# A change to a kernel

A Trainium2 kernel in Tile. Each change is traced through the code before it is run; then its result is given, and at the end why.

## The inputs

The reference program's inputs, by name, type and shape:

~~~text
x: float32 [4, 128, 64, 64]
L0_conv_Wq: float32 [128, 128]
L0_conv_bq: float32 [128]
L0_conv_Wk: float32 [128, 128]
L0_conv_bk: float32 [128]
L0_conv_Wv: float32 [128, 128]
L0_conv_bv: float32 [128]
L1_conv_weightsxx: float32 [64, 64, 5]
L1_conv_weightsidentity: float32 [64, 64, 6]
L1_conv_XhatXhat: float32 [128, 128, 5, 5]
L1_conv_identity: float32 [128, 128, 1, 1]
L1_conv_indsxx: int32 [5, 5]
L1_conv_indsidentity: int32 [5, 5]
L2_conv_Wx: float32 [128, 128]
L2_conv_bx: float32 [128]
L2_conv_Wp: float32 [128, 128]
L2_conv_bp: float32 [128]
L2_conv_f_conv_w: float32 [64, 4]
L2_conv_f_conv_b: float32 [64]
L2_conv_f_Wd: float32 [64, 64]
L2_conv_f_bd: float32 [64]
L2_conv_f_WB: float32 [64, 64]
L2_conv_f_WC: float32 [64, 64]
L2_conv_f_Alog: float32 [64, 64]
L2_conv_f_D: float32 [64]
L2_conv_r_conv_w: float32 [64, 4]
L2_conv_r_conv_b: float32 [64]
L2_conv_r_Wd: float32 [64, 64]
L2_conv_r_bd: float32 [64]
L2_conv_r_WB: float32 [64, 64]
L2_conv_r_WC: float32 [64, 64]
L2_conv_r_Alog: float32 [64, 64]
L2_conv_r_D: float32 [64]
L3_conv_offset_w1: float32 [128, 128, 3, 3]
L3_conv_offset_b1: float32 [128]
L3_conv_offset_w2: float32 [18, 128, 1, 1]
L3_conv_offset_b2: float32 [18]
L3_conv_main_w: float32 [128, 128, 3, 3]
L3_conv_main_b: float32 [128]
~~~

## The kernel

This version passes the check below. Parts that the changes do not touch are left out, as marked.

~~~python
from contextlib import ExitStack
from itertools import chain
import concourse.bass as bass
import concourse.tile as tile
from concourse import mybir
from concourse._compat import with_exitstack
from concourse.masks import make_identity
F32 = mybir.dt.float32
I32 = mybir.dt.int32
AF = mybir.ActivationFunctionType
ALU = mybir.AluOpType
AX = mybir.AxisListType
PSUM = bass.MemoryType.PSUM
DRAM = bass.MemoryType.DRAM
P = 128
GROUPS = 32
GN_EPS = 1e-5
CH = 1024
MM = 512
HALF = P // 2
PAD = 2
Z_LOW, Z_HIGH = 1e-25, 1e25
PRODUCT, HOP, SLOT, PACE, ENDPACE, AHEAD = 0.86, 1.7, 0.7, 2.8, 1.5, 4
BQ, BK, BX, BP, CONVB, BD, DSKIP, MAINB, CONVW, ALOG = 0, 1, 2, 3, 4, 5, 6, 7, 8, 12
# ... lines 25 to 41 left out
):
    nc = tc.nc
    B, C, H, W = x.shape
    L = H * W
    NCH = L // CH
    NST = vecs.shape[1] - ALOG
    KC = 4
    SG, NI = 32, P // 32
    NTAP = xhat.shape[1]
    HP, WP = H + 2 * PAD, W + 2 * PAD
    NJT = L // P
    NM = L // MM
    TPM = MM // P
    RPM = MM // W
    scale = float(C) ** -0.5
    xf = x.rearrange("b c h w -> b c (h w)")
    of = out.rearrange("b c h w -> b c (h w)")
    const = ctx.enter_context(tc.tile_pool(name="const", bufs=1))
    small = ctx.enter_context(tc.tile_pool(name="small", bufs=2))
    dram = ctx.enter_context(tc.tile_pool(name="dram", bufs=2, space=DRAM))
    ps = ctx.enter_context(tc.tile_pool(name="ps", bufs=1, space=PSUM))
    pools, ready = {}, set()
    more = None
    def bank(tag, name):
        return pools.get(tag, ps).tile([P, MM], F32, tag=tag, name=name)
    vec = const.tile([P, ALOG + NST], F32, name="vec")
    nc.scalar.dma_start(vec, vecs)
    wv = const.tile([P, C], F32, name="wv")
    nc.scalar.dma_start(wv, mats[:, 2, :])
    lower = ExitStack()
    pools["big"] = lower.enter_context(tc.tile_pool(name="big", bufs=1))
    pools["bg"] = lower.enter_context(tc.tile_pool(name="bg", bufs=2))
    setup = ExitStack()
    early = setup.enter_context(tc.tile_pool(name="early", bufs=1))
    wm = early.tile([P, 4, C], F32, name="wm")
    nc.scalar.dma_start(wm, mats[:, :4, :])
    wback = const.tile([P, 2, C], F32, name="wback")
# ... lines 79 to 81 left out
    ident = const.tile([P, P], F32, name="ident")
    make_identity(nc, ident)
    ones = const.tile([P, P], F32, name="ones")
    nc.gpsimd.memset(ones, 1.0)
    mhalf = const.tile([P, 1], F32, name="mhalf")
    nc.gpsimd.memset(mhalf, -0.5)
    gcols = const.tile([P, 2, 32], F32, name="gcols")
    nc.gpsimd.memset(gcols, 0.0)
    gsz = C // GROUPS
    def col(i):
        return vec[:, i : i + 1]
    ssm_sb = early.tile([P, 3, HALF], F32, name="ssm_sb")
    nc.scalar.dma_start(ssm_sb, ssm)
    bdiag = const.tile([P, 3, C], F32, name="bdiag")
# ... lines 96 to 99 left out
    NK, NQ = P // SG, NST // NI
    a_neg = const.tile([P, NK * NQ], F32, name="a_neg")
    every = early.tile([P, NK, NQ, NI], F32, name="every")
# ... lines 103 to 108 left out
    sel = const.tile([P, SG], F32, name="sel")
    skip = const.tile([P, P], F32, name="skip")
    wqk = const.tile([P, C], F32, name="wqk")
    bqk = const.tile([P, 1], F32, name="bqk")
    bv_c = const.tile([P, 1], F32, name="bv_c")
    nc.scalar.dma_start(bv_c, bv.rearrange("o c -> c o"))
    with tc.tile_pool(name="qk", bufs=1) as tmp:
        wt = tmp.tile([P, 2, C], F32, name="wt")
# ... lines 117 to 126 left out
    zall = const.tile([P, B * NJT], F32, name="zall")
    zsel = const.tile([P, 1], F32, name="zsel")
    nc.vector.tensor_reduce(zsel, ident[:, 0:P:32], AX.X, ALU.add)
    wtap = const.tile([P, KC, C], F32, name="wtap")
    edge = const.tile([P, KC - 1], F32, name="edge")
    cbias = small.tile([P, 1], F32, tag="cbias", bufs=1, name="cbias")
    hbias = const.tile([P, 1], F32, name="hbias")
    def scan_constants():
# ... lines 135 to 150 left out
        mine = early.tile([P, NI], F32, name="mine")
# ... lines 152 to 167 left out
    SUM12, SUM34, HSUM, HDIF = 5, 6, 7, 8
    LSUM, LDIF = 9, 12
    cs = const.tile([P, 15, C], F32, name="cs")
    m3 = cs[:, : main_w.shape[1], :]
    kept = dram.tile([P, NTAP, C], F32, tag="kept", bufs=1, name="kept")
    kept_sums = dram.tile([P, 10, C], F32, tag="kept_s", bufs=1, name="kept_sums")
    def build_conv_weights(tmp, cw):
        taps5 = cw
        xx_sb = tmp.tile([P, NTAP, C], F32, name="xx_sb")
        nc.sync.dma_start(xx_sb, xhat)
        id_sb = tmp.tile([P, C], F32, name="id_sb")
        nc.sync.dma_start(id_sb, identity)
        picked = tmp.tile([P, 2, NTAP, C // 2], F32, name="picked")
        for n, (which, table, inds) in enumerate((("xx", wxx, indsxx), ("id", wid, indsid))):
# ... lines 182 to 185 left out
            tab = tmp.tile([P, nr, oc], F32, name=f"tab{which}")
            nc.sync.dma_start(tab, table)
            ii = tmp.tile([P, NTAP], I32, name=f"ii{which}")
            nc.sync.dma_start(ii, inds.to_broadcast([P, NTAP]))
            fi = tmp.tile([P, NTAP], F32, name=f"fi{which}")
            nc.vector.tensor_copy(fi, ii)
            ng = tmp.tile([P, NTAP], F32, name=f"ng{which}")
# ... lines 193 to 195 left out
            for r in range(nr):
                hit = tmp.tile([P, NTAP], F32, name=f"hit{which}{r}")
# ... lines 198 to 207 left out
            def every(ap):
                return ap.rearrange("p k (o t) -> p k o t", t=2)[:, :NTAP, :, t]
# ... lines 210 to 222 left out
    ASIZE, VSIZE = HP * (W + PAD) + PAD, (H + 2) * (W + 2) + PAD
    def large(n, name):
        return pools["big"].tile([P, ASIZE], F32, tag=f"A{n % 2}", name=name)
    shared = {}
    def exchange(b):
        if b not in shared:
            shared[b] = shared.get(b - 1)
            if shared[b] is None:
                shared[b] = pools["big"].tile([P, L], F32, tag="xt", name="exchange")
        return shared[b]
    NRING = 8
    gn_work = const.tile([P, 2, 2 * 32], F32, name="gn_work")
    gn_sums = const.tile([P, 2, 32 // gsz], F32, name="gn_sums")
    def stats_tile(name):
        return small.tile([P, NM, 6], F32, tag=f"gn_st{name[0]}", name=f"st_{name}")
    class Sums:
        def __init__(self, name):
            self.sums = small.tile([P, 2, NM], F32, tag=f"gn_su{name[0]}", name=f"su_{name}")
            self.away = small.tile([P, 1], F32, tag=f"gn_aw{name[0]}", name=f"aw_{name}")
            self.begun = False
        def sum(self, i):
            return self.sums[:, 0, i : i + 1]
        def squares(self, i, x, pixel):
            if not self.begun:
                nc.scalar.activation(self.away, pixel, AF.Identity, scale=-1.0)
                self.begun = True
            out = junk if len(x.shape) == 2 else junk.rearrange("p (h w) -> p h w", w=W)
            nc.scalar.activation(
                out, x, AF.Square, bias=self.away, accum_out=self.sums[:, 1, i : i + 1]
            )
        def aggregate(self):
            total = gn_sums[:, 0, 0:2]
            nc.vector.tensor_reduce(total, self.sums, AX.X, ALU.add)
            nc.vector.tensor_scalar(gcols[:, :, 0], total, 1.0 / L, None, ALU.mult)
            nc.vector.tensor_tensor(self.away, gcols[:, 0, 0:1], self.away, ALU.add)
            nc.vector.scalar_tensor_tensor(
                gcols[:, 1, 0:1], self.away, self.away, gcols[:, 1, 0:1], ALU.mult, ALU.subtract
            )
    junk = const.tile([P, MM], mybir.dt.bfloat16, name="junk")
    def group_norm(st, name):
        def tile(tag, *shape):
            return small.tile([P, *shape], F32, tag=f"gn_{tag}", name=f"{tag}_{name}")
# ... lines 265 to 269 left out
        turned, after = gn_work[:, 0], gn_work[:, 1]
# ... lines 271 to 277 left out
        total = gn_sums[:, 0]
        nc.vector.tensor_reduce(total, means, AX.X, ALU.add)
        wide = total.unsqueeze(2).to_broadcast([P, 32 // gsz, gsz])
# ... lines 281 to 284 left out
        total = gn_sums[:, 1]
        nc.vector.tensor_reduce(total, means, AX.X, ALU.add)
        wide = total.unsqueeze(2).to_broadcast([P, 32 // gsz, gsz])
# ... lines 288 to 295 left out
    def normalise(dst, src, gn):
        nc.scalar.activation(dst, src, AF.Identity, scale=gn[0], bias=gn[1])
    def attention_start(b, xn):
# ... lines 299 to 305 left out
        v = pools["big"].tile([P, VSIZE], F32, tag="V", name=f"v_{b}")
        v = v[:, : NJT * C].rearrange("p (j c) -> p j c", c=C)
        pvs = {}
        def piece(i):
            cut = bass.ts(i, L // 4)
            normalise(xn[:, cut], xn[:, cut], gn)
        def keys(i):
            tag = "saz"[i % 3] if b == 0 else "s" if i < 3 else ("s", "s2")[i % 2]
            pvs[i] = bank(tag, f"pv_{b}_{i}").rearrange("p (t c) -> p t c", c=C)
            for t in range(TPM):
                nc.tensor.matmul(
                    pvs[i][:, t, :], xn[:, bass.ts(i * TPM + t, P)], wv, start=True, stop=True
                )
        def take(i):
            nc.scalar.copy(v[:, i * TPM : (i + 1) * TPM, :], pvs.pop(i))
# ... lines 321 to 335 left out
    def attention(b, xs, xn, v, st, safe, loads):
        ring = exchange(b).rearrange("p (r m) -> p r m", m=MM)
        later = {}
        rq, acc, zp, mb = {}, {}, {}, {}
        N = NM * NJT
        def after(u, n, f, *args):
            later.setdefault(u + n, []).append((f, args))
        def queries(blk):
            pr = bank("s", f"pr_{b}_{blk}")
            nc.tensor.matmul(pr, wqk, xn[:, bass.ts(blk, MM)], start=True, stop=True)
            rq[blk] = pools["bg"].tile([P, MM], F32, tag="r", name=f"r_{b}_{blk}")
            nc.scalar.activation(rq[blk], pr, AF.Identity, bias=bqk)
        def row_max(blk):
            part = small.tile([P, TPM, NM], F32, tag="part", name=f"part_{b}_{blk}")
# ... lines 350 to 357 left out
            m = small.tile([P, TPM], F32, tag="rmax", name=f"rmax_{b}_{blk}")
# ... lines 359 to 361 left out
            mb[blk] = pools["bg"].tile([P, MM], F32, tag="w", bufs=4, name=f"mb_{b}_{blk}")
            nc.scalar.copy(mb[blk], pb)
        def spread(dst, cols):
            for t in range(TPM):
                nc.tensor.matmul(
                    dst[:, bass.ts(t, P)], cols[:, t : t + 1].to_broadcast([P, P]), ident,
                    start=True, stop=True,
                )
        def scores(u):
            blk, j = divmod(u, NJT)
            sc = bank(("s", "s2")[u % 2], f"sc_{b}_{u}")
            nc.tensor.matmul(sc, xn[:, bass.ts(j, P)], rq[blk], start=True, stop=True)
            pt = ring[:, u % NRING, :]
            if safe:
                nc.vector.tensor_tensor(pt, sc, mb[blk], ALU.subtract)
                nc.scalar.activation(pt, pt, AF.Exp)
            else:
                nc.scalar.activation(pt, sc, AF.Exp)
        def values(u):
            blk, j = divmod(u, NJT)
            if j == 0:
                acc[blk] = bank("a", f"acc_{b}_{blk}")
            nc.tensor.matmul(
                acc[blk], v[:, j, :], ring[:, u % NRING, :], start=j == 0, stop=j == NJT - 1
            )
        due = []
        def sums_due(u):
            beside = "collected" in ready
            ready.discard("collected")
            if due and due[0][1] <= u and (beside or u >= due[0][2]):
                sums(due.pop(0)[0])
                return PRODUCT
            return 0.0
        def sums(u):
            blk, j = divmod(u, NJT)
            if j == 3:
                zp[blk] = bank("z", f"zp_{b}_{blk}")
            for g in range(4):
                nc.tensor.matmul(
                    zp[blk][g * 32 : (g + 1) * 32, :], ones[:, :32],
                    ring[:, (u - 3 + g) % NRING, :], start=j == 3, stop=j == NJT - 1,
                    tile_position=(0, g * 32), skip_group_check=True,
                )
# ... lines 405 to 407 left out
        def side_sums(u):
            blk, j = divmod(u, NJT)
            eng, e = (nc.vector, nc.gpsimd)[j % 2], "dp"[j % 2]
            if j < 2:
                sides[blk, e] = fill.tile([P, MM], F32, tag=f"side{e}", name=f"side{e}_{blk}")
                eng.tensor_copy(sides[blk, e], ring[:, u % NRING, :])
            else:
                s = sides[blk, e]
                eng.tensor_tensor(s, s, ring[:, u % NRING, :], ALU.add)
        def evict_sums(blk):
            zs = None
            if not fill:
                zs = pools["bg"].tile([P, MM], F32, tag="zs", bufs=1, name=f"zs_{b}_{blk}")
                nc.scalar.copy(zs, zp.pop(blk))
            state[blk] = None, zs
        def evict(blk):
            raw = pools["bg"].tile([P, MM], F32, tag="raw", bufs=1, name=f"raw_{b}_{blk}")
            nc.scalar.copy(raw, acc.pop(blk))
            state[blk] = raw, state[blk][1]
# ... lines 427 to 439 left out
        def invert(blk):
            raw, pz = state[blk]
            z = zall[:, b * NJT + blk * TPM : b * NJT + (blk + 1) * TPM]
            nc.vector.tensor_copy(z, pz[:, :TPM])
            zr = small.tile([P, TPM], F32, tag="zr", name=f"zr_{b}_{blk}")
            nc.vector.reciprocal(zr, z)
            state[blk] = raw, zr
        def widen_out(blk):
            raw, zr = state[blk]
            pb = bank("z", f"pzb_{b}_{blk}")
            spread(pb, zr)
            state[blk] = raw, pb
        def settle(blk):
            raw, pb = state.pop(blk)
            cut = bass.ts(blk, MM)
            nc.vector.tensor_tensor(pb, raw, pb, ALU.mult)
            nc.vector.scalar_tensor_tensor(
                xs[:, cut], pb, bv_c, xs[:, cut], ALU.add, ALU.add, accum_out=st.sum(blk)
            )
            st.squares(blk, xs[:, cut], xs[:, 0:1])
# ... lines 460 to 462 left out
        HELD = 4
# ... lines 464 to 499 left out
        def taps_to(n):
            k = MM // C
            to = ring[:, n, :].rearrange("p (k c) -> p k c", c=C)
            part = kept[:, n * k : min((n + 1) * k, NTAP), :]
            if not fill and part.shape[1]:
                nc.sync.dma_start(to[:, : part.shape[1], :], part)
        values(N - 4)
        yield PRODUCT
        while due:
            sums(due.pop(0)[0])
            yield PRODUCT
        for n in range(NRING - 4):
            taps_to(n)
        if not fill:
            sums(N - 1)
            yield PRODUCT
        taps_to(NRING - 4)
        evict_sums(blk)
        values(N - 3)
        taps_to(NRING - 3)
        yield PRODUCT
        turn(blk)
        values(N - 2)
        taps_to(NRING - 2)
        yield PRODUCT
        invert(blk)
        values(N - 1)
        widen_out(blk)
        evict(blk)
        yield PRODUCT
        settle(blk)
        ready.add((b, "attended"))
        if b > 0:
            ready.add("convolving")
    def conv(b, xs, tag, st, weights, k, finish, name, residual=False):
# ... lines 535 to 537 left out
        xp = pools["big"].tile([P, size], F32, tag=tag, name=f"xp{name}_{b}")
# ... lines 539 to 542 left out
        nc.gpsimd.memset(xp[:, pad : hp - pad, wp - pad :], 0.0)
        gn = yield from group_norm(st, f"{name}{b}")
        xh = xs.rearrange("p (h w) -> p h w", w=W)
        def piece(i):
            h0, h1 = i * H // 4, (i + 1) * H // 4
            normalise(xp[:, pad + h0 : pad + h1, pad : pad + W], xh[:, h0:h1, :], gn)
        piece(0)
        yield HOP / 2
        piece(1)
        done = None
        for i in range(NM):
            if i < 2:
                piece(2 + i)
            acc = bank("saz"[i % 3], f"pc{name}_{b}_{i}")
            for t in range(k * k):
                dy, dx = divmod(t, k)
                y = i * RPM + dy
                nc.tensor.matmul(
                    acc.rearrange("p (r w) -> p r w", w=W), weights[:, t, :],
                    xp[:, y : y + RPM, dx : dx + W],
                    start=t == 0, stop=t == k * k - 1 and not residual,
                )
                if t == 2 and done is not None:
                    finish(*done)
                if t % 3 == 2:
                    yield 3 * PRODUCT
            if residual:
                nc.tensor.matmul(acc, ident, xs[:, bass.ts(i, MM)], start=False, stop=True)
            yield PRODUCT
            done = i, acc
        yield HOP
        finish(*done)
    def last_weights():
        half, above = cs[:, LSUM : LSUM + 3, :], cs[:, LDIF : LDIF + 3, :]
        nc.vector.tensor_tensor(half, m3[:, 0:3, :], m3[:, 6:9, :], ALU.add)
        nc.vector.tensor_scalar(half, half, 0.5, None, ALU.mult)
        nc.vector.scalar_tensor_tensor(above, m3[:, 3:6, :], -0.5, half, ALU.mult, ALU.add)
        nc.vector.scalar_tensor_tensor(half, m3[:, 3:6, :], 0.5, half, ALU.mult, ALU.add)
    def conv_last(b, xs, st, finish):
        CK = CH // W // 2
        xp = pools["big"].tile([P, VSIZE], F32, tag="V", name=f"xpl_{b}")
        rows = xp[:, : (H + 2) * W].rearrange("p (h w) -> p h w", w=W)
        nc.gpsimd.memset(rows[:, 0, :], 0.0)
        nc.gpsimd.memset(rows[:, H + 1, :], 0.0)
        gn = yield from group_norm(st, f"m{b}")
        xh = xs.rearrange("p (h w) -> p h w", w=W)
        def flat(t):
            return t.rearrange("p (h w) -> p h w", w=W)
        def piece(c):
            h0, h1 = 2 * CK * c + (c > 0), min(2 * CK * (c + 1) + 1, H)
            normalise(rows[:, 1 + h0 : 1 + h1, :], xh[:, h0:h1, :], gn)
        combined = {}
        def combine(c):
            d = [rows[:, 2 * CK * c + k : 2 * CK * (c + 1) + k - 1 : 2, :] for k in range(4)]
            made = []
            for eng, pairs in (
                (nc.gpsimd, ((2, 1, ALU.subtract), (3, 1, ALU.subtract))),
                (nc.vector, ((1, 2, ALU.add), (0, 2, ALU.subtract))),
            ):
                two = pools["hc"].tile([P, CH], F32, tag="hc", name=f"cb_{b}_{c}_{len(made)}")
                for n, (i, j, op) in enumerate(pairs):
                    made.append(flat(two[:, bass.ts(n, MM)]))
                    eng.tensor_tensor(made[-1], d[i], d[j], op)
            combined[c] = made
        def banks_of(c):
            if c % 2:
                return [bank(tag, f"pl{tag}_{b}_{c}") for tag in "sazy"]
            two = [
                pools["wide"].tile([P, CH], F32, tag="da", bufs=2, name=f"pl{n}_{b}_{c}")
                for n in range(2)
            ]
            return [t[:, bass.ts(h, MM)] for t in two for h in range(2)]
        def products(acc, view, w):
            for n, dx in enumerate((1, 0, 2)):
                to = slice(max(1 - dx, 0), W - max(dx - 1, 0))
                of_ = slice(max(dx - 1, 0), W - max(1 - dx, 0))
                nc.tensor.matmul(
                    flat(acc)[:, :, to], cs[:, w + dx, :], view[:, :, of_],
                    start=n == 0, stop=n == 2, skip_group_check=True,
                )
        def part(c, y):
            return xs[:, bass.ts(c, CH)].rearrange("p (h t w) -> p h t w", t=2, w=W)[:, :, y, :]
        piece(0)
# ... lines 626 to 628 left out
        for c in range(NCH):
            t_, o_, s_, e_ = banks_of(c)
            diff, odd, total, even = combined.pop(c)
            products(t_, diff, LDIF)
            products(s_, total, LSUM)
            products(e_, even, 0)
            products(o_, odd, 6)
# ... lines 636 to 638 left out
            ts_ = pools["bg"].tile([P, MM], F32, tag="w", bufs=4, name=f"t_{b}_{c}")
            nc.scalar.copy(ts_, t_)
            nc.gpsimd.tensor_tensor(part(c, 0), part(c, 0), flat(ts_), ALU.add)
            nc.gpsimd.tensor_tensor(part(c, 1), part(c, 1), flat(ts_), ALU.subtract)
            for y, own in enumerate((e_, o_)):
                nc.vector.scalar_tensor_tensor(
                    part(c, y), flat(s_), col(MAINB), part(c, y), ALU.add, ALU.add
                )
            for y, own in enumerate((e_, o_)):
                nc.vector.tensor_tensor(part(c, y), flat(own), part(c, y), ALU.add)
            finish(c)
            yield HOP
    def more_weights(cw, to):
        w = [cw[:, n * 5 : (n + 1) * 5, :] for n in range(3)]
        half, dif = to[:, 0], to[:, 1]
        nc.vector.tensor_tensor(half, w[0], w[2], ALU.add)
        yield HOP
        nc.vector.tensor_scalar(half, half, 0.5, None, ALU.mult)
        yield HOP
        nc.vector.scalar_tensor_tensor(dif, w[1], -0.5, half, ALU.mult, ALU.add)
        yield HOP
        nc.vector.scalar_tensor_tensor(half, w[1], 0.5, half, ALU.mult, ALU.add)
        yield HOP
    def conv_pairs(b, xs, tag, st, st2, lean):
        NP, CK = H // 2, CH // W // 2
        WQ = W + PAD
# ... lines 665 to 669 left out
        nc.gpsimd.memset(rows[:, PAD : HP - PAD, :PAD], 0.0)
        gn = yield from group_norm(st, f"e{b}")
        diffs = pools["big"].tile([P, VSIZE], F32, tag="V", name=f"df_{b}")
        nc.gpsimd.memset(diffs[:, 2 * (NP + 1) * WQ :], 0.0)
        def by_rows(t, n):
            return [t[:, o : o + n * WQ].rearrange("p (h w) -> p h w", w=WQ) for o in (0, PAD)]
        def piece(i):
            h0, h1 = i * H // 4, (i + 1) * H // 4
            normalise(rows[:, PAD + h0 : PAD + h1, PAD:], xh[:, h0:h1, :], gn)
        def odd(j, n):
            nc.gpsimd.tensor_tensor(
                diffs[:, j * WQ : (j + n) * WQ].rearrange("p (h w) -> p h w", w=WQ),
                rows[:, 2 * j + 1 : 2 * (j + n) : 2, :], rows[:, 2 * j + 2 : 2 * (j + n) + 1 : 2, :],
                ALU.subtract,
            )
        def even(j, n):
            at = (NP + j) * WQ
            nc.gpsimd.tensor_tensor(
                diffs[:, at : at + n * WQ].rearrange("p (h w) -> p h w", w=WQ),
                rows[:, 2 * j + 1 : 2 * (j + n) : 2, :], rows[:, 2 * j : 2 * (j + n) - 1 : 2, :],
                ALU.subtract,
            )
        wide = pools.get("fill") if not lean else None
        if wide:
            NC = NP * WQ + PAD
            combos = wide.tile([P, 3, NC], F32, tag="combos", bufs=1, name="combos")
            nc.gpsimd.memset(combos[:, :, NP * WQ :], 0.0)
            views = [by_rows(combos[:, n, :], NP) for n in range(3)]
        def combine(j, n):
            for m, (p, q, op) in enumerate(
                ((1, 2, ALU.add), (0, 2, ALU.subtract), (3, 1, ALU.subtract))
            ):
                a, b_ = (rows[:, 2 * j + r : 2 * (j + n) + r - 1 : 2, :] for r in (p, q))
                nc.vector.tensor_tensor(views[m][0][:, j : j + n, :], a, b_, op)
        def differences(i):
            last = i == 3
            if wide:
                combine(8 * i, 8)
            odd(8 * i, 8 + last)
            even(8 * i + 1, 8 + last)
        padded, differ = by_rows(xp, HP), by_rows(diffs, 2 * (NP + 1))
        def image(r, dx):
            late = dx // PAD > 0
            dx -= late * PAD
            return padded[late][:, r : r + 2 * CK - 1 : 2, dx : dx + W]
        def diff(r, dx):
            late = dx // PAD > 0
            dx -= late * PAD
            return differ[late][:, r : r + CK, dx : dx + W]
        def combo(n):
            def view(r, dx):
                late = dx // PAD > 0
                dx -= late * PAD
                return views[n][late][:, r : r + CK, dx : dx + W]
            return view
        def chunk(t, c, y):
            v = t[:, bass.ts(c, CH)].rearrange("p (h t w) -> p h t w", t=2, w=W)
            return v[:, :, y, :]
        def flat(t):
            return t.rearrange("p (h w) -> p h w", w=W)
        piece(0)
        yield HOP / 2
        piece(1)
        differences(0)
        K5 = 5
        steps, done = [], None
        taps5 = more[0] if wide else exchange(b)[:, : NTAP * C].rearrange("p (k c) -> p k c", c=C)
        def matrix(w, dx):
            if w < SUM12:
                return taps5[:, w * K5 + dx, :]
            if w < HSUM:
                return cs[:, (w - SUM12) * K5 + dx, :]
            return more[1][:, w - HSUM, dx, :]
        def add(c, y, acc):
            i = 2 * c + y
            nc.vector.scalar_tensor_tensor(
                chunk(xs, c, y), flat(acc), 1.0, chunk(xs, c, y), ALU.mult, ALU.add,
                accum_out=st2.sum(i),
            )
            st2.squares(i, chunk(xs, c, y), xs[:, 0:1])
        for c in range(L // CH):
            j = c * CK
            if c < 2:
                piece(2 + c)
            if c < 3:
                differences(c + 1)
            accs = [
                (bank("s", f"pq_{b}_{c}"), ((SUM12, image, 2 * j + 2), (SUM34, image, 2 * j + 4))),
                (bank("a", f"pe0_{b}_{c}"),
                 ((0, image, 2 * j), (1, diff, j), (3, diff, j + 1))),
                (bank("z", f"pe1_{b}_{c}"),
                 ((0, image, 2 * j + 1), (2, diff, NP + j + 1), (4, diff, NP + j + 2))),
            ]
            if wide:
                total, first, last = (combo(n) for n in range(3))
                accs = [
                    (accs[0][0], (accs[0][1][1], (HSUM, total, j))),
                    (bank("y", f"pm_{b}_{c}"), ((HDIF, diff, j),)),
                    (accs[1][0], ((0, first, j), (3, diff, j + 1))),
                    (accs[2][0], ((2, last, j), (4, diff, NP + j + 2))),
                ]
            for n, (acc, parts) in enumerate(accs):
                k, total = 0, len(parts) * K5
                for w, view, r in parts:
                    for dx in range(K5):
                        k += 1
                        nc.tensor.matmul(
                            flat(acc), matrix(w, dx), view(r, dx),
                            start=k == 1, stop=k == total and (n == 0 or not lean),
                        )
                        if k == 3 and done is not None:
                            done()
                            done = None
                        if k % 3 == 0:
                            yield 3 * PRODUCT
                if n == 0:
                    qs = pools["bg"].tile([P, MM], F32, tag="w", bufs=4, name=f"q_{b}_{c}")
                    def done(acc=acc, qs=qs, c=c):
                        nc.scalar.copy(qs, acc)
                        for y in range(0 if lean else 2):
                            nc.gpsimd.tensor_tensor(
                                chunk(xs, c, y), chunk(xs, c, y), flat(qs), ALU.add
                            )
                    yield PRODUCT
                elif wide and n == 1:
                    def done(acc=acc, c=c):
                        for y, op in enumerate((ALU.subtract, ALU.add)):
                            nc.vector.tensor_tensor(
                                chunk(xs, c, y), chunk(xs, c, y), flat(acc), op
                            )
                else:
                    if lean:
                        nc.tensor.matmul(acc, ident, qs, start=False, stop=True)
                        yield PRODUCT
                    def done(acc=acc, c=c, y=n - len(accs) + 2):
                        add(c, y, acc)
        yield HOP
        done()
        ready.add((b, "convolved"))
        ready.discard("convolving")
        while b > 0 and "wide" in pools:
            yield HOP
    def scan_prep(b, xs, st, mats4):
        bc, dd, dxd, xcd, xsd = mats4
        pad = KC - 1
        xn = pools["big"].tile([P, VSIZE], F32, tag="V", name=f"xn2_{b}")
        nc.gpsimd.memset(xn[:, :pad], 0.0)
        nc.gpsimd.memset(xn[:, pad + L : 2 * pad + L], 0.0)
        gn = yield from group_norm(st, f"s{b}")
        def piece(*chunks):
            for i in chunks:
                cut = slice(i * MM, (i + 1) * MM)
                normalise(xn[:, pad + cut.start : pad + cut.stop], xs[:, cut], gn)
            for i in {i // 2 for i in chunks if i % 2}:
                nc.sync.dma_start(xsd[:, bass.ts(i, CH)], xs[:, bass.ts(i, CH)])
        piece(0)
        piece(NM - 1)
        yield HOP
        return scan_operands(b, xn, mats4, piece)
    def scan_operands(b, xn, mats4, piece):
        bc, dd, dxd, xcd, xsd = mats4
        pad = KC - 1
        EVERY = 5
# ... lines 833 to 835 left out
        def taps(i, *ks):
            if ks[0] == 0:
                pts[i] = bank(ring["pt", i], f"pt_{b}_{i}")
            pt = pts[i]
            t = i * MM
            for k in ks:
                lo = L + 2 * pad - 1 - k - t - (MM - 1)
                views = (xn[:, t + k : t + k + MM], xn[:, lo : lo + MM][:, ::-1])
                for d, view in enumerate(views):
                    r = slice(d * HALF, (d + 1) * HALF)
                    nc.tensor.matmul(
                        pt[r, :], wtap[:, k, r], view,
                        start=k == 0, stop=k == KC - 1,
                        tile_position=(0, d * HALF), skip_group_check=True,
                    )
                    if i == 0 and k == 0:
                        nc.tensor.matmul(
                            pt[r, : pad], ident[:, r], edge, start=False, stop=False,
                            tile_position=(0, d * HALF), skip_group_check=True,
                        )
        def halves(i):
            pt = pts.pop(i)
            if b > 0:
                nc.scalar.activation(xc[:, bass.ts(i, MM)], pt, AF.Identity, scale=0.5, bias=hbias)
            else:
                nc.vector.tensor_scalar(xc[:, bass.ts(i, MM)], pt, 0.5, hbias, ALU.mult, ALU.add)
            ths[i] = pt if b > 0 else pools["bg"].tile(
                [P, MM], F32, tag="w", bufs=4, name=f"th_{b}_{i}"
            )
            nc.scalar.activation(ths[i], pt, AF.Tanh, scale=0.5, bias=hbias)
        def silu(i):
            cut = bass.ts(i, MM)
            nc.vector.scalar_tensor_tensor(
                xc[:, cut], ths.pop(i), 1.0, xc[:, cut], ALU.add, ALU.mult
            )
            if i % 2:
                c = i // 2
                nc.sync.dma_start(xcd[c], xc[:, bass.ts(c, CH)])
        def product(i, m, tag):
            pb = bank(tag, f"pb{m}_{b}_{i}")
            nc.tensor.matmul(pb, bdiag[:, m, :], xc[:, bass.ts(i, MM)], start=True, stop=True)
            return pb
        def row(i, m):
            bs = pools["bg"].tile([P, MM], F32, tag="w", bufs=4, name=f"bs{m}_{b}_{i}")
            (nc.scalar.copy if m == 1 or b > 0 else nc.vector.tensor_copy)(bs, pbs.pop((i, m)))
            c, h = divmod(i, CH // MM)
            nc.sync.dma_start(bc[m - 1][c][:, bass.ts(h, MM)], bs)
        def softplus(i):
            pz = pzs[i]
            nc.scalar.activation(delta[:, bass.ts(i, MM)], pz, AF.Relu, bias=col(BD))
            nc.scalar.activation(pz, pz, AF.Abs, bias=col(BD))
        def digits(i):
            cut = bass.ts(i, MM)
            pz, u = pzs.pop(i), us[i]
            nc.vector.scalar_tensor_tensor(pz, u, 1.0, pz, ALU.subtract, ALU.subtract)
            nc.vector.tensor_tensor(delta[:, cut], delta[:, cut], pz, ALU.subtract)
        def join(c):
            for i in range(c * CH // MM, (c + 1) * CH // MM):
                cut = bass.ts(i, MM)
                eng = nc.vector if b > 0 and c >= NCH // 2 else nc.gpsimd
                eng.tensor_tensor(delta[:, cut], delta[:, cut], us.pop(i), ALU.add)
            nc.sync.dma_start(dd[c], delta[:, bass.ts(c, CH)])
        def drives(c):
            cut = bass.ts(c, CH)
            nc.gpsimd.tensor_tensor(xc[:, cut], delta[:, cut], xc[:, cut], ALU.mult)
            nc.sync.dma_start(dxd[c], xc[:, cut])
        def delta_product(i):
            pzs[i] = product(i, 0, ring["pz", i])
        def row_product(i, m):
            pbs[i, m] = product(i, m, "a")
        def exp(i):
            nc.scalar.activation(pzs[i], pzs[i], AF.Exp, scale=-1.0)
            tag = ("r", "r", "raw", "zs")[i % 4]
            us[i] = pools["bg"].tile(
                [P, MM], F32, tag=tag, bufs=2 if tag == "r" else 1, name=f"u1_{b}_{i}"
            )
            nc.scalar.activation(us[i], pzs[i], AF.Identity, bias=ones[:, 0:1])
        def logs(i, j):
            for n in range(i, j):
                nc.scalar.activation(us[n], us[n], AF.Ln)
# ... lines 916 to 918 left out
        slots = {}
        def at(slot, f, *args):
            slots.setdefault(slot, []).append((f, args))
# ... lines 922 to 935 left out
        PER = CH // MM
# ... lines 937 to 958 left out
    KG = NK // 2
    TICKS = NCH * 2 * NQ * KG
    def scan_core(mats4, ynds, before, widen, result):
# ... lines 962 to 964 left out
        ]
        rows, rep, dbs, hcs, hold, yacc, xcs, last = {}, {}, {}, {}, {}, {}, {}, {}
        das = {}
        pooled = {}
        def to_pool(i):
            if i not in pooled:
                n = i % 5
                pooled[i] = (
                    i % 3 == 2 if "wide" in pools
                    else n == 1 if "drives" in ready
                    else n % 2 == 0 if "operands" in ready else n % 2 == 1
                )
            return pooled[i]
        def at(i):
            b, c, d, q, g = ticks[i]
            n = (d * KG + g) * NQ + q
            return slice(n, n + 1)
        def load(i):
            b, c, d, q, g = ticks[i]
            (bmat, cmat), dd, dxd, xcd, _ = mats4[b]
            if q == 0:
                assert (b, "operands", c) in ready
                for name, src in (("de", dd), ("dx", dxd)):
                    t = pools["rep"].tile([P, CH], F32, tag=name, name=f"{name}_{b}_{c}_{d}_{g}")
# ... lines 989 to 992 left out
            if g == 0:
                for name, src in (("b", bmat), ("c", cmat)):
                    t = pools["rows"].tile([P, CH], F32, tag=name, name=f"{name}r_{b}_{c}_{d}_{q}")
# ... lines 996 to 998 left out
            if d == 0 and q == NQ - 2 and g == 0:
                xcs[b, c] = pools["rows"].tile([P, CH], F32, tag="xc", bufs=1, name=f"xcr_{b}_{c}")
                nc.sync.dma_start(xcs[b, c], xcd[c])
        def decay(i, h):
            b, c, d, q, g = ticks[i]
            if h == 0:
                das[i] = []
            elif "wide" in pools:
                return
            size = CH if "wide" in pools else MM
            pool = pools.get("wide") or pools["s2"]
            da = pool.tile([P, size], F32, tag="da", bufs=2 if size == CH else 3, name=f"da_{i}_{h}")
            das[i].append(da)
# ... lines 1012 to 1014 left out
        def drive(i):
            b, c, d, q, g = ticks[i]
            dbs[i] = pools["rows"].tile([P, CH], F32, tag="db", name=f"db_{i}")
            nc.gpsimd.tensor_tensor(dbs[i], rep["dx", b, c, d, g], rows["b", b, c, d, q], ALU.mult)
        def recur(i):
            b, c, d, q, g = ticks[i]
            hc = pools["hc"].tile([P, CH], F32, tag="hc", name=f"hc_{i}")
            db, before = dbs.pop(i), 0.0 if c == 0 else last[b][:, at(i)]
            size = CH // len(das[i])
            for n, da in enumerate(das.pop(i)):
                cut = bass.ts(n, size)
                h = hc[:, cut] if to_pool(i) else da
                nc.vector.tensor_tensor_scan(h, da, db[:, cut], before, ALU.mult, ALU.add)
                before = h[:, size - 1 : size]
                if not to_pool(i):
                    nc.vector.tensor_tensor(
                        hc[:, cut], h, rows["c", b, c, d, q][:, cut], ALU.mult
                    )
            hcs[i], hold[i] = hc, before
        def keep(i):
            b, c, d, q, g = ticks[i]
            if i not in hold:
                return
            end = hold.pop(i)
            if b not in last:
                last[b] = small.tile([P, NK * NQ], F32, tag="last", name=f"last_{b}")
            if c + 1 < NCH:
                nc.scalar.copy(last[b][:, at(i)], end)
        def weigh(i):
            b, c, d, q, g = ticks[i]
            if to_pool(i):
                nc.gpsimd.tensor_tensor(hcs[i], hcs[i], rows["c", b, c, d, q], ALU.mult)
        def collect(i):
# ... lines 1048 to 1085 left out
            ys = pools["bg"].tile([P, MM], F32, tag="ys", name=f"ys_{b}_{c}_{d}")
# ... lines 1087 to 1090 left out
        def do(step, i, *args):
            if 0 <= i < n:
                step(i, *args)
# ... lines 1094 to 1112 left out
    def scan_end(b, xs, st, yt, pieces):
        for i in pieces:
            cut = bass.ts(i, MM)
            po = bank("saz"[i % 3], f"po_{b}_{i}")
            nc.tensor.matmul(po, ident, xs[:, cut], start=True, stop=False)
            nc.tensor.matmul(po, wback[:, i % 2, :], yt[:, cut], start=False, stop=True)
            yield 2 * PRODUCT
            nc.scalar.activation(
                xs[:, cut], po, AF.Identity, bias=col(BP), accum_out=st.sum(i)
            )
            yield PRODUCT
            st.squares(i, xs[:, cut], xs[:, i * MM : i * MM + 1])
    def program(safe):
# ... lines 1126 to 1131 left out
        def load(tile, b):
            for c in range(NCH):
                nc.sync.dma_start(tile[:, bass.ts(c, CH)], xf[b][:, bass.ts(c, CH)])
                yield 0.0
        def start(b, after=0):
            while b > 0 and (b - 1, "read") not in ready:
                yield 0.0
            for _ in range(after):
                yield 0.0
            xn = large(b, f"x_{b}")[:, :L]
            yield from load(xn, b)
            for _ in range(after):
                yield 0.0
            return (yield from attention_start(b, xn))
        def front(b, xn, v):
# ... lines 1147 to 1153 left out
            def mat(name):
                return dram.tile([NCH, P, CH], F32, tag=name, name=f"{name}_{b}")
            mats4[b] = (
                [mat("bm"), mat("cm")], mat("dd"), mat("dxd"), mat("xcd"),
                dram.tile([P, L], F32, tag="xsd", bufs=B, name=f"xsd_{b}"),
            )
            ynds[b] = dram.tile([NM, P, MM], F32, tag="ynd", bufs=B, name=f"ynd_{b}")
# ... lines 1161 to 1165 left out
        def stage(b, pieces, done):
            if b not in ends:
                xs = pools["big"].tile([P, L], F32, tag=("xt", "A0")[b % 2], name=f"xt_{b}")
# ... lines 1169 to 1179 left out
        def end(b, pieces):
            xs, st, yt = ends[b]
            yield from scan_end(b, xs, st, yt, pieces)
        def back(b):
            xs, st, _ = ends[b]
            def put(i, acc):
                cut = bass.ts(i, MM)
                to = pools["bg"].tile([P, MM], F32, tag="w", bufs=4, name=f"o_{b}_{i}")
                nc.scalar.activation(to, acc, AF.Identity, bias=col(MAINB))
                nc.sync.dma_start(of[b][:, cut], to)
# ... lines 1190 to 1196 left out
        def both(*gens):
            gens, last = list(gens), None
            while gens:
                for g in list(gens):
                    try:
                        yield next(g)
                    except StopIteration as stop:
                        gens.remove(g)
                        last = stop.value if stop.value is not None else last
            return last
        PER = CH // MM
        inner, last = range(PER, NM - PER), range(NM - PER, NM)
# ... lines 1209 to 1221 left out
        with ExitStack() as es, tc.manual_schedule():
            if safe:
                pools["big"] = es.enter_context(tc.tile_pool(name="big_safe", bufs=1))
                pools["bg"] = es.enter_context(tc.tile_pool(name="bg_safe", bufs=2))
            banks = es.enter_context(ExitStack())
            pools["s2"] = banks.enter_context(tc.tile_pool(name=f"narrow{safe}", bufs=1, space=PSUM))
            pools.pop("wide", None)
            turns = []
            def widen():
                wide = (B - 1, "all") in ready or "convolving" in ready
                def swap():
                    old, new = ("s2", "wide") if wide else ("wide", "s2")
                    banks.close()
                    del pools[old]
                    turns.append(new)
                    pools[new] = banks.enter_context(
                        tc.tile_pool(name=f"{new}{safe}_{len(turns)}", bufs=1, space=PSUM)
                    )
                return swap if wide != ("wide" in pools) else None
            work = images()
            if not safe:
                with tc.tile_pool(name="fill", bufs=2) as pools["fill"]:
                    while not (0, "begun") in ready:
                        next(work)
                    more = [
                        pools["fill"].tile([P, NTAP, C], F32, tag="taps", bufs=1, name="taps"),
                        pools["fill"].tile([P, 2, 5, C], F32, tag="more", bufs=1, name="more"),
                    ]
                    with tc.tile_pool(name="tables", bufs=1) as tmp:
# ... lines 1251 to 1257 left out
            pools["rep"] = es.enter_context(tc.tile_pool(name=f"rep{safe}", bufs=3))
            pools["rows"] = es.enter_context(tc.tile_pool(name=f"rows{safe}", bufs=3))
            pools["hc"] = es.enter_context(tc.tile_pool(name=f"hc{safe}", bufs=8))
            pace = PACE
            def before(b):
                nonlocal pace
                while (b, "operands", 0) not in ready:
                    next(work)
                if b + 1 == B:
                    pace = ENDPACE
            def result():
                while (B - 1, "staged") not in ready:
                    next(work, None)
                return ends[B - 1][2]
# ... lines 1272 to 1288 left out
    fit = small.tile([P, B * NJT], F32, tag="fit", bufs=1, name="fit")
# ... lines 1290 to 1292 left out
    fits = small.tile([P, 1], F32, tag="fits", bufs=1, name="fits")
    nc.vector.tensor_reduce(fits, fit, AX.X, ALU.add)
    out_of_range = small.tile([P, 1], I32, tag="oor", bufs=1, name="out_of_range")
# ... lines 1296 to 1304 left out
    def both(name):
        return np.concatenate([np.asarray(i[f"{l2}f_{name}"]), np.asarray(i[f"{l2}r_{name}"])])
    def c_of(a):
        return np.asarray(a).reshape(P, -1)
# ... lines 1309 to 1311 left out
    def radial(a):
        return np.repeat(np.asarray(a).transpose(1, 2, 0), 2, axis=0)
    def taps(a):
        a = np.asarray(a)
        return a.transpose(1, 2, 3, 0).reshape(a.shape[1], -1, a.shape[0])
# ... lines 1317 to 1331 left out
def kernel(**inputs):
# ... lines 1333 to 1337 left out
    args = [
        nc.dram_tensor(k, v.shape, mybir.dt.from_np(v.dtype), kind="ExternalInput").ap()
# ... lines 1340 to 1342 left out
    args.append(nc.dram_tensor("out_0_dram", shape, F32, kind="ExternalOutput").ap())
# ... lines 1344 to 1348 left out
~~~

## The check

Each version is built for the chip and then run in the instruction-level simulator with its race detector on. The run must end, and the outputs must be finite and agree with the reference within bounds. A version can fail by a data race, a semaphore race, a deadlock, NaN or inf, wrong values, a read of memory that it has not written, or a refusal by the build. The simulator fills memory that was never written with NaN and refuses most reads of bytes that still belong to an earlier tile. Tile gives a tile its slot at its first write; tiles of one tag take their slots in the order in which the code first writes them, while other ready work may be reordered; a deadlock over slots is found when the kernel is built. The race detector takes semaphore waits and drains, with what follows from them, as order. Queue order serves between TensorE's matmuls and transposes, except in the row-tile case below; on another engine it does not order a compute instruction's write after an earlier compute instruction's read, whatever the distance. It also counts as data races, when nothing orders them, two engines on one PSUM bank and 32-partition quadrant, reads included; two matmuls from different row tiles of one tiling mode into one bank and quadrant; and two Pool instructions in which different Q7 cores both read or both write the same 16 partitions, the cores being counted from each operand's start partition. A wait on an engine's compute instruction covers its earlier compute instructions. Most reads of SBUF or PSUM bytes last written under another tensor's name are refused, padding included.

## Change 1, to the kernel above

~~~diff
--- before.py
+++ after.py
@@ -732,7 +732,7 @@
         piece(1)
         differences(0)
         K5 = 5
-        steps, done = [], None
+        done = None
         taps5 = more[0] if wide else exchange(b)[:, : NTAP * C].rearrange("p (k c) -> p k c", c=C)
         def matrix(w, dx):
             if w < SUM12:
@@ -747,60 +747,91 @@
                 accum_out=st2.sum(i),
             )
             st2.squares(i, chunk(xs, c, y), xs[:, 0:1])
-        for c in range(L // CH):
-            j = c * CK
+        def advance(c):
             if c < 2:
                 piece(2 + c)
             if c < 3:
                 differences(c + 1)
+        def group(acc, parts, begun=False):
+            nonlocal done
+            k, of_all = 0, len(parts) * K5
+            for w, view, r in parts:
+                for dx in range(K5):
+                    k += 1
+                    nc.tensor.matmul(
+                        flat(acc), matrix(w, dx), view(r, dx),
+                        start=k == 1 and not begun, stop=k == of_all, skip_group_check=lean,
+                    )
+                    if k == 3 and done is not None:
+                        done()
+                        done = None
+                    if k % 3 == 0:
+                        yield 3 * PRODUCT
+        NCK, held, owns = L // CH, {}, {}
+        def shared_of(c):
+            j = c * CK
+            held[c] = bank("sz"[c % 2], f"pq_{b}_{c}")
+            yield from group(
+                held[c], ((SUM12, image, 2 * j + 2), (SUM34, image, 2 * j + 4))
+            )
+        def second_of(c):
+            nonlocal done
+            j, acc = c * CK, held.pop(c)
+            yield from group(
+                acc, ((0, image, 2 * j + 1), (2, diff, NP + j + 1), (4, diff, NP + j + 2)), True
+            )
+            done = lambda: add(c, 1, acc)
+        def first_of(c):
+            nonlocal done
+            j, acc = c * CK, owns.pop(c)
+            yield from group(
+                acc, ((0, image, 2 * j), (1, diff, j), (3, diff, j + 1)), True
+            )
+            done = lambda: add(c, 0, acc)
+        def part(c):
+            owns[c] = bank("a", f"pe0_{b}_{c}")
+            nc.scalar.copy(owns[c], held[c])
+        for c in range(NCK + 1 if lean else 0):
+            if c < NCK:
+                advance(c)
+                yield from shared_of(c)
+                done = lambda c=c: part(c)
+            if c > 0:
+                yield from second_of(c - 1)
+            else:
+                yield HOP
+                done()
+                done = None
+            if c < NCK:
+                yield from first_of(c)
+        for c in range(0 if lean else NCK):
+            j = c * CK
+            advance(c)
+            total, first, last = (combo(n) for n in range(3))
             accs = [
-                (bank("s", f"pq_{b}_{c}"), ((SUM12, image, 2 * j + 2), (SUM34, image, 2 * j + 4))),
-                (bank("a", f"pe0_{b}_{c}"),
-                 ((0, image, 2 * j), (1, diff, j), (3, diff, j + 1))),
-                (bank("z", f"pe1_{b}_{c}"),
-                 ((0, image, 2 * j + 1), (2, diff, NP + j + 1), (4, diff, NP + j + 2))),
+                (bank("s", f"pq_{b}_{c}"), ((SUM34, image, 2 * j + 4), (HSUM, total, j))),
+                (bank("y", f"pm_{b}_{c}"), ((HDIF, diff, j),)),
+                (bank("a", f"pe0_{b}_{c}"), ((0, first, j), (3, diff, j + 1))),
+                (bank("z", f"pe1_{b}_{c}"), ((2, last, j), (4, diff, NP + j + 2))),
             ]
-            if wide:
-                total, first, last = (combo(n) for n in range(3))
-                accs = [
-                    (accs[0][0], (accs[0][1][1], (HSUM, total, j))),
-                    (bank("y", f"pm_{b}_{c}"), ((HDIF, diff, j),)),
-                    (accs[1][0], ((0, first, j), (3, diff, j + 1))),
-                    (accs[2][0], ((2, last, j), (4, diff, NP + j + 2))),
-                ]
             for n, (acc, parts) in enumerate(accs):
-                k, total = 0, len(parts) * K5
-                for w, view, r in parts:
-                    for dx in range(K5):
-                        k += 1
-                        nc.tensor.matmul(
-                            flat(acc), matrix(w, dx), view(r, dx),
-                            start=k == 1, stop=k == total and (n == 0 or not lean),
-                        )
-                        if k == 3 and done is not None:
-                            done()
-                            done = None
-                        if k % 3 == 0:
-                            yield 3 * PRODUCT
+                yield from group(acc, parts)
                 if n == 0:
                     qs = pools["bg"].tile([P, MM], F32, tag="w", bufs=4, name=f"q_{b}_{c}")
                     def done(acc=acc, qs=qs, c=c):
                         nc.scalar.copy(qs, acc)
-                        for y in range(0 if lean else 2):
+                        for y in range(2):
                             nc.gpsimd.tensor_tensor(
                                 chunk(xs, c, y), chunk(xs, c, y), flat(qs), ALU.add
                             )
                     yield PRODUCT
-                elif wide and n == 1:
+                elif n == 1:
                     def done(acc=acc, c=c):
                         for y, op in enumerate((ALU.subtract, ALU.add)):
                             nc.vector.tensor_tensor(
                                 chunk(xs, c, y), chunk(xs, c, y), flat(acc), op
                             )
                 else:
-                    if lean:
-                        nc.tensor.matmul(acc, ident, qs, start=False, stop=True)
-                        yield PRODUCT
                     def done(acc=acc, c=c, y=n - len(accs) + 2):
                         add(c, y, acc)
         yield HOP
~~~

### Trace

1. Hunks in the diff's order.
   - `steps, done = [], None` becomes `done = None`.
   - The `piece`/`differences` prologue becomes `advance(c)`, with the same bounds.
   - A generator `group(acc, parts, begun)` carries the matmul loop. Its `start` is dropped when `begun`, and `skip_group_check=lean` is new.
   - Lean path: `shared_of` puts the common sum in bank tag s (c even) or z (c odd). `part` copies it with ScalarE into tag a. `second_of` accumulates onto the s/z bank and `first_of` onto a. The loop is skewed by one chunk.
   - Non-lean path: only the four-group form with `combo` stays, without `if wide`.
   - The lean `qs` tile and the lean identity matmul go.

2. Names and scope. `group`, `second_of` and `first_of` declare `nonlocal done`, which is bound in `conv_pairs` by `done = None` and later by `def done`. The lambdas in `second_of` and `first_of` close over that call's own `c` and `acc`, and the loop's lambda binds `c=c`. So a late call does not pick up a later chunk. `steps` is not read in the printed lines.

3. Lean loop by hand. CH is 1024 and CK = CH // W // 2; NCK = L // CH, called n below.
   - c=0: `advance(0)`; ten matmuls into pq_0 (s), the first with start. At k==3 `done` is None. Then `done = part(0)`, `yield HOP`, `done()`: `owns[0]` takes a, and ScalarE copies s to a. `first_of(0)` adds 15 matmuls onto a. `done = add(0,0)`.
   - c=1: `shared_of(1)` into z; at k==3 `add(0,0)` is emitted and reads a. Then `done = part(1)`. `second_of(0)` adds 15 matmuls onto s; at k==3 `part(1)` copies z to a. `done = add(0,1)`. `first_of(1)` onto a; at k==3 `add(0,1)` reads s. `done = add(1,0)`.
   - c=2: `shared_of(2)` writes s, and `add(1,0)` is emitted at k==3. `second_of(1)` onto z emits `part(2)`, and so on.
   - c=n: no shared group. `second_of(n-1)` emits `add(n-1,0)` at k==3 and leaves `add(n-1,1)`, which the closing `done()` emits.
   Every chunk gets each of its two adds once, and none is lost.

4. Do the slots cycle? `ps` has bufs=1. Tag s: pq_2 is first written in `shared_of(2)`, and the last reader of pq_0, `add(0,1)`, is emitted in `first_of(1)`, before it. Tag z: pq_3 follows `add(1,1)`, emitted in `first_of(2)`. Tag a: pe0_1 is first written by `part(1)` in `second_of(0)`, after `add(0,0)` in `shared_of(1)`. Each release precedes the next first write in code order, so this loop makes no cycle on itself.

5. Can another generator take s, a or z between yields? s is now held from `shared_of(c)` to `add(c,1)`, longer than before, and z from the odd shared group. An outsider asking for s in that window would wait for a release written later, on the same in-order PE queue. Printed users of those tags are attention, `conv`, `scan_end`, `scan_operands` and `conv_last`, all image work. `keys` uses s for b>0, but `start(b)` of a next image waits for `(b - 1, "read")`. The scan's decay banks are in `s2` or `wide`. The interleaving in `images` and the bank of `collect` are left out, so this is a residual risk only. Tags a and z were already held open across yields in the same generator before.

6. Do the accumulating matmuls onto s/z add? `shared_of` starts with `start=k == 1`, and `flat(acc)` covers all 512 columns and 128 partitions, so every written-bit ends set. The later start=False matmuls in `second_of` therefore add. The earlier `stop` does not matter to the bits: the Trainium skill's PSUM page says the last flag has no observable effect on hardware.

7. The seed in a is the sharp point. ScalarE writes it and `first_of` never starts a group. The PSUM page warns that engine writes neither set nor clear the bits: a matmul without the first flag adds where the bit is set and overwrites where it is clear, and only a zero seed is safe either way. So which bits does bank a hold at `first_of(0)`?
   - A start that covers part of the columns would leave the rest clear. `spread` and `keys` do that, with four 128-column starts.
   - Printed `spread` targets: `pzb` is in z. The bank of `pb` in `row_max` is left out, but it precedes the value products of the last block.
   - `keys` takes a only for `b == 0`, before attention.
   - The last use of a in attention is `acc[blk]`: `start=j == 0` over [P, MM], followed through `values(N - 1)`. That matmul writes 512 columns on all four quadrants.
   - `turn` is left out, but `acc` is live in a until `evict`, so `turn` cannot take that slot.
   - Other printed users of a, such as `row_product`, `scan_end`, `conv` and `conv_last`, also start over full columns; `conv_last` starts with dx=1, whose `to` is the full width.
   So the bits are set and the seed is added to. From chunk 1 on, `first_of` itself keeps them set.

8. Are the tile's bytes its own? `part` writes all 512 columns of pe0 under its own name before `first_of` accumulates onto them. An fp32 ScalarE write to PSUM is legal, as is its PSUM read.

9. Bank conflicts. `part(c)` reads one of s/z and writes a. `second_of(c-1)` writes the other of s/z on PE meanwhile, a different bank. `second_of(c)` comes later onto the bank read by `part(c)`; this is a write after a read on the same tile, which Tile tracks. `first_of(c)` against `part(c)` is also the same tile. `add` on VectorE reads a bank after its group's last matmul. No pair is left unordered.

10. Arithmetic. Old row 0: identity × qs plus own terms (0 at 2j, 1, 3). New: seed plus the same three parts. Old row 1: (0 at 2j+1), 2, 4 plus qs. New: the same onto the shared sum itself. `part` copies before `second_of(c)` spoils it. Values agree up to fp32 order.

11. In-place xs. `piece(2)` and `piece(3)` still come in `advance(0)` and `advance(1)`; `add(0,0)` is the first add, later than before. The `squares` pixel `xs[:, 0:1]` lies in chunk 0, row 0, updated by `add(0,0)` first, as before. `advance(c)` runs before every group that reads `differences(c + 1)`; `second_of` only runs later than before.

12. Non-lean without `fill`. `wide = pools.get("fill") if not lean else None` could be None while `lean` is False, and then `views` is never bound and `combo` fails at the build. The call of `conv_pairs` sits in left-out lines of `front`, including what `safe` passes. The printed lines do not settle it.

13. Weighing. Slots, order, values and scope close. The riskiest new access is the start=False accumulation onto the ScalarE seed in a; it is closed by `acc[blk]` having covered the full bank with `start=j == 0`. Two unseen matters remain: a non-lean call without `fill` (a build refusal) and an outside user of s or z (a deadlock). The forecast is a pass.

Verdict before the run: it passes the check (chance of passing: 66 in 100).

### Result

The version passed the check.

## Why change 1 passed

A near version deadlocked:

~~~text
DeadlockException: Deadlock detected!
Tile db_206_7375 (needed by I-7376, InstTensorTensor from kernel.py::1049) is waiting for a slot of tag 'db' of pool 'rowsFalse' (bufs=3); all of that tag's slots are held by db_203_7327, db_204_7344, db_205_7366.
Tile cr_0_3_0_8_7385 (needed by I-7386, InstDMACopy from kernel.py::1028) is waiting for a slot of tag 'c' of pool 'rowsFalse' (bufs=3); all of that tag's slots are held by cr_0_3_0_5_7295, cr_0_3_0_6_7325, cr_0_3_0_7_7361.
Tile pe0_1_1_7342 (needed by I-7343, InstTensorCopy from kernel.py::793) is waiting for a slot of tag 's' of pool 'ps' (bufs=1); all of that tag's slots are held by pq_1_0_7180.
[cut]
~~~

From that version to this one:

~~~diff
--- before.py
+++ after.py
@@ -771,5 +771,5 @@
         def shared_of(c):
             j = c * CK
-            held[c] = bank("saz"[2 * c % 3], f"pq_{b}_{c}")
+            held[c] = bank("sz"[c % 2], f"pq_{b}_{c}")
             yield from group(
                 held[c], ((SUM12, image, 2 * j + 2), (SUM34, image, 2 * j + 4))
@@ -790,5 +790,5 @@
             done = lambda: add(c, 0, acc)
         def part(c):
-            owns[c] = bank("saz"[(2 * c + 1) % 3], f"pe0_{b}_{c}")
+            owns[c] = bank("a", f"pe0_{b}_{c}")
             nc.scalar.copy(owns[c], held[c])
         for c in range(NCK + 1 if lean else 0):
~~~

The place most likely to break is tag `a` with one slot: `part(c)` makes its first write in the middle of `second_of(c - 1)`. `owns[c] = bank("a", f"pe0_{b}_{c}")` keeps it right. The earlier holder, pe0 of chunk c-1, has its last reader `add(c - 1, 0)` emitted in `shared_of(c)`, before that copy. `bank("sz"[c % 2], ...)` likewise gives a sum's bank back in time: `add(c, 1)` is emitted in `first_of(c + 1)`, before `shared_of(c + 2)` first writes the tag again.

The near version rotated both names. `"saz"[2 * c % 3]` put pq_1_0 in s, and `"saz"[(2 * c + 1) % 3]` put pe0_1_1 in s too. Its copy is emitted after three matmuls of `second_of(0)`, which still accumulates onto pq_1_0; that tile's last reader, `add(0, 1)`, is written later, in `first_of(1)`. The message names exactly this pair, pe0_1_1 waiting for pq_1_0. The `db` and `c` waits are likely downstream, since the message is cut.

The rule, in a kernel that runs under `tc.manual_schedule()` as this one does: with `bufs=1`, a tile's first write must come after its predecessor's last reader in code order if that reader depends on the write or on work written behind it on its engine.

The start=False sum onto the ScalarE seed adds only where the bits are set. The Trainium skill's PSUM page states this and calls only a zero seed safe either way, so this version relies on the bits that earlier matmuls left set in bank a.

On a chip. No chip run of this version is shown, and a pass in the simulator leaves that open.

The trace in hindsight. The forecast was right. Step 4 decided it: it set each tag's first write against the last reader of the tile before, and found `add(0,0)` emitted ahead of `part(1)`. In the near version `part(1)` took s instead, ahead of `add(0,1)`, the last reader of that bank. Step 7 closed the seed, though partly on left-out lines: the bank of `pb` in `row_max`, and `turn`.



The pass settles, for this build and simulation, the outside user of s or z in step 5 and the non-lean call without `fill` in step 12; neither doubt was met as a fault. Both rested on left-out lines of `images` and `front`.

To carry over. When a skewed loop assigns one-slot PSUM tags, list for each tag the emission point of the old tile's last reader and of the new tile's first write; under `tc.manual_schedule()`, a deferred copy emitted inside another group must not take the bank that this group still accumulates in if that bank's last reader depends on the copy or on work written behind it on its engine.
